# A change to a kernel

A Trainium2 kernel in raw Bass. Each change is traced through the code before it is run; then its result is given, and at the end why.

## The inputs

From the reference program:

~~~python
kernel_name = 'mk_perceiver_d1_seqx_r8_4521a3'
~~~

The reference program's inputs, by name, type and shape:

~~~text
x: float32 [1, 128, 512]
ctx_4096: float32 [1, 2048, 512]
L0_xattn_Wq: float32 [512, 4096]
L0_xattn_Wk: float32 [512, 1024]
L0_xattn_Wv: float32 [512, 1024]
L0_xattn_Wo: float32 [4096, 512]
L0_xattn_q_norm_w: float32 [128]
L0_xattn_k_norm_w: float32 [128]
L0_attn_in_proj_w: float32 [10304, 512]
L0_attn_conv_weight: float32 [6144, 4]
L0_attn_conv_bias: float32 [6144]
L0_attn_dt_bias: float32 [64]
L0_attn_A_log: float32 [64]
L0_attn_D: float32 [64]
L0_attn_norm_weight: float32 [4096]
L0_attn_out_proj_w: float32 [512, 4096]
L0_ffn_weight: float32 [512, 512]
L0_ffn_bias: float32 [512]
L0_ffn_lora_A: float32 [3, 16, 512]
L0_ffn_lora_B: float32 [3, 512, 16]
L0_ffn_lora_start_indices: int32 [4]
~~~

## The kernel

This version passes the check below. Parts that the changes do not touch are left out, as marked.

~~~python
from contextlib import ExitStack
import numpy as np
import concourse.bass as bass
from concourse import mybir
F32 = mybir.dt.float32
F32R = mybir.dt.float32r
I32 = mybir.dt.int32
ALU = mybir.AluOpType
ACT = mybir.ActivationFunctionType
AX = mybir.AxisListType
P = 128
Q = 128
CTX = 2048
KV = CTX + Q
DM = 512
DC = DM // P
HD = 128
HEADS, GROUPS = 32, 8
HPG = HEADS // GROUPS
TILES = KV // P
CHUNK = 512
CHUNKS = CTX // CHUNK
PARTS = CHUNKS + 1
SCORE_BANKS = 5
KT_BATCH = 4
KT_BATCHES = -(-TILES // KT_BATCH)
KN_SLOTS = 2 * KT_BATCH
RMS_EPS = 1e-6
MH, MP, MN, MG = 64, 64, 128, 8
MI = MH * MP
GW = MI // MG
GH = MH // MG
CONV = MI + 2 * MG * MN
TAPS = 4
XBC_TILES = CONV // P
X_TILES = MI // P
BLK = 512
XBC_BLKS, GATE_BLKS = CONV // BLK, MI // BLK
TPB = BLK // P
LN_EPS = 1e-5
ADAPTERS, RANK = 3, 16
AR = ADAPTERS * RANK
def perceiver_program(nc, x, ctx_t, wq, wkv, wo, q_norm, k_norm, w_xbc, w_gate, w_dt, conv_w, conv_b,
                      dt_bias, a_log, d_skip, norm_w, w_out, ffn_w, ffn_b, lora_a, lora_b, starts, picks, out):
    st = ExitStack()
    with st:
        def sem(name):
            return st.enter_context(nc.semaphore(name))
        def sb(name, shape, dt=F32):
            return st.enter_context(nc.sbuf_tensor(name, shape, dt))
        ident = sb("ident", [P, P])
        res = sb("res", [P, DM])
# ... lines 53 to 58 left out
        qkw = sb("qkw", [P, 4])
        bank = [st.enter_context(nc.psum_tensor(f"bank{n}", [P, 512], F32)) for n in range(8)]
        at = ExitStack()
        def asb(name, shape, dt=F32):
            return at.enter_context(nc.sbuf_tensor(name, shape, dt))
        kv_hi = asb("kv_hi", [P, DC, KV], F32R)
        kv_lo = asb("kv_lo", [P, DC, KV], F32R)
        kt_hi = asb("kt_hi", [P, KV], F32R)
        kt_lo = asb("kt_lo", [P, KV], F32R)
        v_hi = asb("v_hi", [P, TILES, HD], F32R)
        v_lo = asb("v_lo", [P, TILES, HD], F32R)
        probs = asb("probs", [P, HPG, KV])
        wkv_raw = asb("wkv_raw", [P, DC, 2 * HD])
        wkv_hi = asb("wkv_hi", [P, DC, 2 * HD], F32R)
        wkv_lo = asb("wkv_lo", [P, DC, 2 * HD], F32R)
        wx_raw = asb("wx_raw", [P, 4, DM])
        wx_hi = asb("wx_hi", [P, 4, DM], F32R)
        wx_lo = asb("wx_lo", [P, 4, DM], F32R)
        qt_hi = asb("qt_hi", [P, HPG * Q], F32R)
        qt_lo = asb("qt_lo", [P, HPG * Q], F32R)
        q_raw = asb("q_raw", [P, HPG, HD])
        q_tmp = asb("q_tmp", [P, HPG, HD])
        pt_hi = [asb(f"pt_hi{n}", [P, HPG * Q], F32R) for n in range(2)]
        pt_lo = [asb(f"pt_lo{n}", [P, HPG * Q], F32R) for n in range(2)]
        o_hi = asb("o_hi", [P, HPG * Q], F32R)
        o_lo = asb("o_lo", [P, HPG * Q], F32R)
        kn = asb("kn", [P, KN_SLOTS, HD])
# ... lines 86 to 92 left out
        part_max = asb("part_max", [P, HPG, PARTS])
        neg_max = asb("neg_max", [P, HPG])
        part_sum = asb("part_sum", [P, HPG, PARTS])
        row_sum = asb("row_sum", [P, HPG])
        inv_sum = asb("inv_sum", [P, HPG])
# ... lines 98 to 110 left out
        after = sb("after", [P, P])
# ... lines 112 to 141 left out
        wkv_in = sem("wkv_in")
# ... lines 143 to 152 left out
        wkv_hi_ok = sem("wkv_hi_ok")
# ... lines 154 to 156 left out
        last_scores = sem("last_scores")
        scores = sem("scores")
        part_max_ok = sem("part_max_ok")
        max_ok = sem("max_ok")
        exp_ok = sem("exp_ok")
# ... lines 162 to 164 left out
        q_raw_ok = sem("q_raw_ok")
# ... lines 166 to 170 left out
        qt_ok = sem("qt_ok")
        qt_hi_ok = sem("qt_hi_ok")
        qt_lo_ok = sem("qt_lo_ok")
        kv_done = sem("kv_done")
        k_ms_ok = sem("k_ms_ok")
        k_rs_ok = sem("k_rs_ok")
        kn_ok = sem("kn_ok")
        v_hi_ok = sem("v_hi_ok")
        v_lo_ok = sem("v_lo_ok")
        k_tp = sem("k_tp")
        kt_hi_ok = sem("kt_hi_ok")
        kt_lo_ok = sem("kt_lo_ok")
        p_tp = sem("p_tp")
        pt_hi_ok = sem("pt_hi_ok")
        pt_lo_ok = sem("pt_lo_ok")
        pv_done = sem("pv_done")
        o_hi_ok = sem("o_hi_ok")
        o_lo_ok = sem("o_lo_ok")
        wo_done = sem("wo_done")
        res_ok = sem("res_ok")
# ... lines 191 to 231 left out
        LOOPED = GROUPS - 1
        SMALL2, FFN_LOADS = 7, 6
        N_BLKS = XBC_BLKS + GATE_BLKS
        W_OUT_AT = N_BLKS % 8
        N_SC = HPG * CHUNKS
        N_EX = HPG * PARTS
        PIECE = 512
        block = st.enter_context(nc.Block())
        def kv_bank(j):
            return bank[2 + j % 3]
        def batch_tiles(b):
            return range(KT_BATCH * b, min(KT_BATCH * b + KT_BATCH, TILES))
        @block.sync
        def _(sp):
            sp.dma_start(res[:, :], x).then_inc(x_in, 16)
            sp.dma_start(qkw[:, 0:1], q_norm).then_inc(small_in, 16)
            sp.dma_start(qkw[:, 1:2], k_norm).then_inc(small_in, 16)
            sp.dma_start(wkv_raw[:, :, :], wkv[0]).then_inc(wkv_in, 16)
            for n in range(CHUNKS):
                sp.dma_start(probs[:, :, n * CHUNK:(n + 1) * CHUNK], ctx_t[:, :, n * CHUNK:(n + 1) * CHUNK])\
# ... lines 252 to 254 left out
            def load_next_projections(i):
                sp.wait_ge(wkv_ok, i + 1)
                sp.dma_start(wkv_raw[:, :, :], wkv[bass.ds(i + 1, 1)].rearrange("g p c n -> p (g c) n")).then_inc(wkv_in, 16)
                sp.wait_ge(wx_ok, i * 2 + 1)
                sp.dma_start(wx_raw[:, :, :], wq[bass.ds(i + 1, 1)].rearrange("g p c n -> p (g c) n")).then_inc(wx_in, 16)
                sp.wait_ge(wx_ok, i * 2 + 2)
                sp.dma_start(wx_raw[:, :, :], wo[bass.ds(i, 1)].rearrange("g p c n -> p (g c) n")).then_inc(wx_in, 16)
# ... lines 262 to 289 left out
        def _(pool):
            steps = [0]
            def link(ins):
                steps[0] += 1
                ins.then_inc(pool_step, 1)
                pool.wait_ge(pool_step, steps[0])
# ... lines 296 to 303 left out
            def layernorm_root(n):
                pool.wait_ge(ln_var, n)
                nc.gpsimd.tensor_tensor(rstd[:, :], mv[:, 1:2], neghalf[:, 0:1], ALU.pow).then_inc(ln_rs, 1)
            def weights_lo(hi_ready, count, raw, hi, lo, done, cols):
                pool.wait_ge(hi_ready, count)
                r, h, l = (t[:, :, :].rearrange("p c n -> p (c n)") for t in (raw, hi, lo))
                for at_ in range(0, cols, PIECE):
                    s = slice(at_, at_ + PIECE)
                    last = nc.gpsimd.tensor_tensor(l[:, s], r[:, s], h[:, s], ALU.subtract)
                last.then_inc(done, 1)
            def key_root(p, j):
                pool.wait_ge(k_ms_ok, p * TILES + (j + 1))
                nc.gpsimd.tensor_tensor(k_rs[:, j:j + 1], k_ms[:, j:j + 1], rms_eps[:, 0:1], ALU.add).then_inc(k_rs_ok, 1)
                pool.wait_ge(k_rs_ok, p * (2 * TILES) + (2 * j + 1))
                nc.gpsimd.tensor_tensor(k_rs[:, j:j + 1], k_rs[:, j:j + 1], neghalf[:, 0:1], ALU.pow).then_inc(k_rs_ok, 1)
            def query_root(p):
                pool.wait_ge(q_ms_ok, p + 1)
                nc.gpsimd.tensor_tensor(q_rs[:, :], q_ms[:, :], inv_hd[:, :], ALU.mult).then_inc(q_rs_ok, 1)
                pool.wait_ge(q_rs_ok, p * 3 + 1)
                nc.gpsimd.tensor_tensor(q_rs[:, :], q_rs[:, :], rms_eps[:, :], ALU.add).then_inc(q_rs_ok, 1)
                pool.wait_ge(q_rs_ok, p * 3 + 2)
                nc.gpsimd.tensor_tensor(q_rs[:, :], q_rs[:, :], neghalf[:, 0:HPG], ALU.pow).then_inc(q_rs_ok, 1)
# ... lines 326 to 332 left out
            def group(i, more):
                if more:
                    weights_lo(wx_hi_ok, i * 2 + 2, wx_raw, wx_hi, wx_lo, wx_ok, 4 * DM)
                    weights_lo(wkv_hi_ok, i + 2, wkv_raw, wkv_hi, wkv_lo, wkv_ok, DC * 2 * HD)
                    for j in range(TILES):
                        key_root(i + 1, j)
                        if j == 3:
                            query_root(i + 1)
                        if j in (7, 9, 11, 13):
                            k = (j - 7) // 2
                            pool.wait_ge(wx_hi_ok, i * 2 + 3)
                            part = nc.gpsimd.tensor_tensor(wx_lo[:, k, :], wx_raw[:, k, :], wx_hi[:, k, :], ALU.subtract)
                            if k == 3:
                                part.then_inc(wx_ok, 1)
                else:
                    weights_lo(wx_hi_ok, i * 2 + 2, wx_raw, wx_hi, wx_lo, wx_ok, 4 * DM)
# ... lines 349 to 383 left out
        def _(act):
            def hi_part(dst, src, done):
                nc.scalar.activation(dst, src, ACT.Copy).then_inc(done, 1)
            def key_squares(p, j):
                act.wait_ge(kv_done, p * TILES + (j + 1))
                if not (isinstance(p, int) and j == 0):
                    act.wait_ge(k_ms_ok, p * TILES + j)
                nc.scalar.activation(junk[:, :], kv_bank(j)[:, 0:HD], ACT.Square, scale=HD ** -0.5,
                                     accum_out=k_ms[:, j:j + 1]).then_inc(k_ms_ok, 1)
            def values_hi(j):
                hi_part(v_hi[:, j, :], kv_bank(j)[:, HD:2 * HD], v_hi_ok)
            def keys_hi(p, b):
                t = batch_tiles(b)
                act.wait_ge(k_tp, p * KT_BATCHES + (b + 1))
                hi_part(kt_hi[:, t.start * P:t.stop * P], bank[5][:, 0:len(t) * P], kt_hi_ok)
            def queries_raw(p):
                act.wait_ge(q_done, p + 1)
                nc.scalar.activation(q_raw[:, :, :].rearrange("p h d -> p (h d)"), bank[6][:, :], ACT.Copy)\
                    .then_inc(q_raw_ok, 1)
            def queries_hi(p):
                act.wait_ge(qt_ok, p + 1)
                hi_part(qt_hi[:, :], q_tmp[:, :, :].rearrange("p h d -> p (h d)"), qt_hi_ok)
            def exps_hi(i, j):
                act.wait_ge(p_tp, i * TILES + (j + 1))
                if j >= 2:
                    act.wait_ge(pv_done, i * TILES + (j - 1))
                hi_part(pt_hi[j % 2][:, :], bank[(j + 1) % 2][:, :], pt_hi_ok)
            act.wait_ge(ctx_in[0], 16)
            hi_part(kv_hi[:, :, 0:CHUNK], probs[:, :, 0:CHUNK], ctx_hi_ok)
            act.wait_ge(ln_tp, 1)
# ... lines 414 to 428 left out
            def group(i, more):
                for h in range(HPG):
                    act.wait_ge(max_ok, i * HPG + (h + 1))
                    for c in range(PARTS):
                        if c < CHUNKS:
                            src, dst = bank[(CHUNKS * h + c) % SCORE_BANKS][:, :], probs[:, h, c * CHUNK:(c + 1) * CHUNK]
                        else:
                            src, dst = bank[5][:, h * P:(h + 1) * P], probs[:, h, CTX:KV]
                        nc.scalar.activation(dst, src, ACT.Exp, bias=neg_max[:, h:h + 1],
                                             accum_out=part_sum[:, h, c:c + 1]).then_inc(exp_ok, 1)
                if more:
                    queries_raw(i + 1)
                exps_hi(i, 0)
                for j in range(TILES):
                    if j + 1 < TILES:
                        exps_hi(i, j + 1)
                    if j + 1 == TILES:
                        act.wait_ge(pv_done, i * TILES + TILES)
                        hi_part(o_hi[:, :], bank[6][:, :], o_hi_ok)
                    if more:
                        key_squares(i + 1, j)
                        act.wait_ge(pv_done, i * TILES + (j + 1))
                        values_hi(j)
                        if j == 8:
                            queries_hi(i + 1)
                        if j >= 6 and (j - 6) % KT_BATCH == 0 and j < 15:
                            keys_hi(i + 1, (j - 6) // KT_BATCH)
                if more:
                    keys_hi(i + 1, 3)
                    keys_hi(i + 1, 4)
# ... lines 459 to 461 left out
            act.wait_ge(ln_tp, 2)
            nc.scalar.activation(xnt[:, :, :].rearrange("p c n -> p (c n)"), bank[0][:, :], ACT.Copy).then_inc(xnt_ok, 1)
            act.wait_ge(small2_in, 16 * SMALL2)
            nc.scalar.activation(neg_a[:, :], alog[:, :], ACT.Exp).then_inc(sp_act, 1)
# ... lines 466 to 469 left out
            def last_tap(n):
                act.wait_ge(blk_done, n + 1)
                if n >= 2:
                    act.wait_ge(conv_ok, n - 1)
                for t in range(TPB):
                    k = TPB * n + t
                    last = nc.scalar.activation(cacc[n % 2][:, t, :], bank[2 + n % 2][:, t * P:(t + 1) * P], ACT.Identity,
                                                scale=cw[:, k, TAPS - 1:TAPS], bias=cb[:, k:k + 1])
                last.then_inc(tap0_ok, 1)
            def conv_silu(n):
                act.wait_ge(taps_ok, n + 1)
                if n < GATE_BLKS:
                    if n >= 2:
                        act.wait_ge(x_tp, n - 1)
                    dst = xc_t[n % 2][:, :, :]
                else:
                    dst = bc_t[:, TPB * (n - GATE_BLKS):TPB * (n - GATE_BLKS + 1), :]
                nc.scalar.activation(dst, cacc[n % 2][:, :, :], ACT.Silu).then_inc(conv_ok, 1)
            def x_back(n):
                act.wait_ge(x_tp, n + 1)
                nc.scalar.activation(xs[:, n * BLK:(n + 1) * BLK], bank[4 + n % 2][:, :], ACT.Copy).then_inc(xs_ok, 1)
# ... lines 491 to 525 left out
        def _(dve):
            steps = [0]
            def link(ins):
                steps[0] += 1
                ins.then_inc(dve_step, 1)
                dve.wait_ge(dve_step, steps[0])
            def lo_part(dst, src, hi, done):
                nc.vector.tensor_tensor(dst, src, hi, ALU.subtract).then_inc(done, 1)
            def layernorm(n):
                link(nc.vector.bn_stats(stats[:, :], res[:, :]))
                link(nc.vector.bn_aggr(mv[:, :], stats[:, :]))
                nc.vector.tensor_scalar(mv[:, 1:2], mv[:, 1:2], LN_EPS, None, ALU.add).then_inc(ln_var, 1)
                dve.wait_ge(ln_rs, n)
                nc.vector.tensor_scalar(xn[:, :], res[:, :], mv[:, 0:1], rstd[:, 0:1], ALU.subtract, ALU.mult)\
                    .then_inc(ln_out, 1)
            def weights_hi(raw, hi, done):
                nc.vector.tensor_copy(hi[:, :, :], raw[:, :, :]).then_inc(done, 1)
            def keys_normed(p, j):
                dve.wait_ge(k_rs_ok, p * (2 * TILES) + (2 * j + 2))
                if j >= KN_SLOTS:
                    dve.wait_ge(k_tp, p * KT_BATCHES + (j // KT_BATCH - 1))
                nc.vector.tensor_scalar(kn[:, j % KN_SLOTS, :], kv_bank(j)[:, 0:HD], k_rs[:, j:j + 1], None, ALU.mult)\
                    .then_inc(kn_ok, 1)
            def values_lo(p, j):
                dve.wait_ge(v_hi_ok, p * TILES + (j + 1))
                lo_part(v_lo[:, j, :], kv_bank(j)[:, HD:2 * HD], v_hi[:, j, :], v_lo_ok)
            def keys_lo(p, b):
                t = batch_tiles(b)
                s = slice(t.start * P, t.stop * P)
                dve.wait_ge(kt_hi_ok, p * KT_BATCHES + (b + 1))
                lo_part(kt_lo[:, s], bank[5][:, 0:len(t) * P], kt_hi[:, s], kt_lo_ok)
            def queries_squares(p):
                dve.wait_ge(q_raw_ok, p + 1)
                nc.vector.tensor_tensor(q_tmp[:, :, :], q_raw[:, :, :], q_raw[:, :, :], ALU.mult).then_inc(q_sq_ok, 1)
                dve.wait_ge(q_sq_ok, p + 1)
                nc.vector.tensor_reduce(q_ms[:, :], q_tmp[:, :, :], AX.X, ALU.add).then_inc(q_ms_ok, 1)
            def queries_normed(p):
                dve.wait_ge(q_rs_ok, p * 3 + 3)
                nc.vector.tensor_tensor(q_tmp[:, :, :], q_raw[:, :, :], q_rs[:, :].unsqueeze(2).broadcast_to([P, HPG, HD]),
                                        ALU.mult).then_inc(qn_ok, 1)
            def queries_weighted(p):
                dve.wait_ge(q_tp, p + 1)
                nc.vector.tensor_scalar(q_tmp[:, :, :].rearrange("p h d -> p (h d)"), bank[7][:, :], qkw[:, 2:3], None,
                                        ALU.mult).then_inc(qt_ok, 1)
            def queries_lo(p):
                dve.wait_ge(qt_hi_ok, p + 1)
                lo_part(qt_lo[:, :], q_tmp[:, :, :].rearrange("p h d -> p (h d)"), qt_hi[:, :], qt_lo_ok)
            def exps_lo(i, j):
                dve.wait_ge(pt_hi_ok, i * TILES + (j + 1))
                lo_part(pt_lo[j % 2][:, :], bank[(j + 1) % 2][:, :], pt_hi[j % 2][:, :], pt_lo_ok)
            dve.sem_inc(res_ok, 1)
            dve.wait_ge(x_in, 16)
            dve.wait_ge(const_ok, 5)
            layernorm(1)
            dve.wait_ge(small_in, 32)
            link(nc.vector.tensor_scalar(qkw[:, 2:3], qkw[:, 0:1], qkw[:, 1:2], float(HD) ** -0.5, ALU.mult, ALU.mult))
            dve.wait_ge(wkv_in, 16)
            weights_hi(wkv_raw, wkv_hi, wkv_hi_ok)
            dve.wait_ge(xt_hi_ok, 1)
# ... lines 585 to 606 left out
            keys_normed(0, TILES - 1)
            keys_lo(0, 3)
            keys_lo(0, 4)
            def group(i, more):
                if more:
                    dve.wait_ge(wx_in, i * 32 + 32)
                    dve.wait_ge(q_done, i + 1)
                    dve.wait_ge(wo_done, i * HPG + 1)
                    weights_hi(wx_raw, wx_hi, wx_hi_ok)
                    dve.wait_ge(wkv_in, i * 16 + 32)
                    dve.wait_ge(kv_done, i * TILES + TILES)
                    weights_hi(wkv_raw, wkv_hi, wkv_hi_ok)
                dve.wait_ge(last_scores, i + 1)
                nc.vector.tensor_reduce(part_max[:, :, CHUNKS], bank[5][:, :].rearrange("p (h n) -> p h n", h=HPG),
                                        AX.X, ALU.max).then_inc(part_max_ok, 1)
                for h in range(HPG):
                    for c in range(CHUNKS):
                        n = CHUNKS * h + c
                        dve.wait_ge(scores, i * N_SC + (n + 1))
                        nc.vector.tensor_reduce(part_max[:, h, c:c + 1], bank[n % SCORE_BANKS][:, :], AX.X, ALU.max)\
                            .then_inc(part_max_ok, 1)
                    dve.wait_ge(part_max_ok, i * (N_SC + 1) + (CHUNKS * (h + 1) + 1))
                    nc.vector.tensor_reduce(neg_max[:, h:h + 1], part_max[:, h, :], AX.X, ALU.max, negate=True)\
                        .then_inc(max_ok, 1)
                exps_lo(i, 0)
                for j in range(TILES):
                    if j + 1 < TILES:
                        exps_lo(i, j + 1)
                    if j == 1:
                        dve.wait_ge(exp_ok, i * N_EX + N_EX)
                        nc.vector.tensor_reduce(row_sum[:, :], part_sum[:, :, :], AX.X, ALU.add).then_inc(sum_ok, 1)
                        dve.wait_ge(sum_ok, i + 1)
                        nc.vector.reciprocal(inv_sum[:, :], row_sum[:, :]).then_inc(inv_ok, 1)
                    if more and j >= 1:
                        keys_normed(i + 1, j - 1)
                    if j + 1 == TILES:
                        dve.wait_ge(o_hi_ok, i + 1)
                        lo_part(o_lo[:, :], bank[6][:, :], o_hi[:, :], o_lo_ok)
                    if more:
                        values_lo(i + 1, j)
                        if j == 2:
                            queries_squares(i + 1)
                        if j == 4:
                            queries_normed(i + 1)
                        if j == 7:
                            queries_weighted(i + 1)
                        if j == 9:
                            queries_lo(i + 1)
                        if j >= 6 and (j - 6) % KT_BATCH == 0 and j < 15:
                            keys_lo(i + 1, (j - 6) // KT_BATCH)
                    if j == 6:
                        if more:
                            dve.wait_ge(q_done, i + 2)
                            dve.wait_ge(wx_in, i * 32 + 48)
                        else:
                            dve.wait_ge(wo_done, i * HPG + 1)
                            dve.wait_ge(wx_in, i * 32 + 32)
                        weights_hi(wx_raw, wx_hi, wx_hi_ok)
                if more:
                    keys_normed(i + 1, TILES - 1)
                    keys_lo(i + 1, 3)
                for h in range(HPG):
                    dve.wait_ge(wo_done, i * HPG + (h + 2))
                    dve.wait_ge(res_ok, i * HPG + (h + 1))
                    if h == 0:
                        dve.wait_ge(inv_ok, i + 1)
                    nc.vector.scalar_tensor_tensor(out=res[:, :], in0=bank[7 - h % 2][:, :], scalar=inv_sum[:, h:h + 1],
                                                   in1=res[:, :], op0=ALU.mult, op1=ALU.add).then_inc(res_ok, 1)
                if more:
                    keys_lo(i + 1, 4)
            with dve.Fori(0, LOOPED) as i:
                group(i, True)
            group(LOOPED, False)
            dve.wait_ge(res_ok, HPG * GROUPS + 1)
            layernorm(2)
            dve.wait_ge(small2_in, 16 * SMALL2)
            dve.wait_ge(dt_done, 1)
            X, NA, E, U, L, T = (sp_t[:, k, :] for k in range(6))
# ... lines 685 to 722 left out
            def segments(g):
                if g >= 2:
                    dve.wait_ge(seg_done, 2 * (g - 1))
                nc.vector.tensor_tensor(seg[g % 2][:, :, :], a_dt[:, g * GH:(g + 1) * GH].unsqueeze(2).broadcast_to([P, GH, P]),
                                        after[:, :].unsqueeze(1).broadcast_to([P, GH, P]), ALU.mult).then_inc(seg_ok, 1)
# ... lines 728 to 766 left out
        def _(pe):
            def split_product(dst, a_hi, a_lo, b_hi, b_lo, start, stop):
                nc.tensor.matmul(dst, a_hi, b_hi, start=start, stop=False)
                nc.tensor.matmul(dst, a_hi, b_lo, start=False, stop=False)
                return nc.tensor.matmul(dst, a_lo, b_hi, start=False, stop=stop)
            def rows_transposed(n):
                pe.wait_ge(ln_out, n)
                for c in range(DC):
                    last = nc.tensor.transpose(bank[0][:, c * P:(c + 1) * P], xn[:, c * P:(c + 1) * P], ident[:, :])
                last.then_inc(ln_tp, 1)
            def queries():
                for c in range(DC):
                    last = split_product(bank[6][:, :], kv_hi[:, c, CTX:KV], kv_lo[:, c, CTX:KV], wx_hi[:, c, :], wx_lo[:, c, :],
                                         c == 0, c == DC - 1)
                last.then_inc(q_done, 1)
            def queries_transposed(p):
                pe.wait_ge(qn_ok, p + 1)
                for h in range(HPG):
                    last = nc.tensor.transpose(bank[7][:, h * P:(h + 1) * P], q_tmp[:, h, :], ident[:, :])
                last.then_inc(q_tp, 1)
            def keys_values(p, j):
                if j >= 3:
                    pe.wait_ge(v_lo_ok, p * TILES + (j - 2))
                    pe.wait_ge(kn_ok, p * TILES + (j - 2))
                t = slice(j * P, (j + 1) * P)
                for c in range(DC):
                    last = split_product(kv_bank(j)[:, 0:2 * HD], kv_hi[:, c, t], kv_lo[:, c, t], wkv_hi[:, c, :], wkv_lo[:, c, :],
                                         c == 0, c == DC - 1)
                last.then_inc(kv_done, 1)
            def keys_transposed(p, b):
                t = batch_tiles(b)
                pe.wait_ge(kn_ok, p * TILES + t.stop)
                if b >= 1:
                    pe.wait_ge(kt_lo_ok, p * KT_BATCHES + b)
                for k, j in enumerate(t):
                    last = nc.tensor.transpose(bank[5][:, k * P:(k + 1) * P], kn[:, j % KN_SLOTS, :], ident[:, :])
                last.then_inc(k_tp, 1)
            pe.sem_inc(wo_done, 1)
            pe.wait_ge(const_ok, 5)
# ... lines 806 to 821 left out
                    keys_transposed(0, (j - 6) // KT_BATCH)
            keys_transposed(0, 3)
            keys_transposed(0, 4)
            def group(i, more):
                def exps_transposed(j):
                    if j == 0:
                        pe.wait_ge(exp_ok, i * N_EX + (3 * PARTS + 1))
                    elif j == 1:
                        pe.wait_ge(exp_ok, i * N_EX + N_EX)
                    if j >= 2:
                        pe.wait_ge(pt_lo_ok, i * TILES + (j - 1))
                    for h in range(HPG):
                        last = nc.tensor.transpose(bank[(j + 1) % 2][:, h * P:(h + 1) * P], probs[:, h, j * P:(j + 1) * P],
                                                   ident[:, :])
                    last.then_inc(p_tp, 1)
                pe.wait_ge(qt_lo_ok, i + 1)
                pe.wait_ge(kt_lo_ok, i * KT_BATCHES + KT_BATCHES)
                for h in range(HPG):
                    s = slice(h * P, (h + 1) * P)
                    last = split_product(bank[5][:, s], qt_hi[:, s], qt_lo[:, s], kt_hi[:, CTX:KV], kt_lo[:, CTX:KV], True, True)
                last.then_inc(last_scores, 1)
                pe.wait_ge(v_lo_ok, i * TILES + TILES)
                for h in range(HPG):
                    s = slice(h * P, (h + 1) * P)
                    for c in range(CHUNKS):
                        n = CHUNKS * h + c
                        if n >= SCORE_BANKS:
                            m = n - SCORE_BANKS
                            pe.wait_ge(exp_ok, i * N_EX + (m // CHUNKS * PARTS + m % CHUNKS + 1))
                        k = slice(c * CHUNK, (c + 1) * CHUNK)
                        split_product(bank[n % SCORE_BANKS][:, :], qt_hi[:, s], qt_lo[:, s], kt_hi[:, k], kt_lo[:, k], True, True)\
                            .then_inc(scores, 1)
                if more:
                    pe.wait_ge(res_ok, i * HPG + 1)
                    pe.wait_ge(wx_ok, i * 2 + 2)
                    queries()
                    pe.wait_ge(wkv_ok, i + 2)
                    pe.wait_ge(exp_ok, i * N_EX + (3 * PARTS + 1))
                    keys_values(i + 1, 0)
                exps_transposed(0)
                exps_transposed(1)
                for j in range(TILES):
                    if 1 <= j < TILES - 1:
                        exps_transposed(j + 1)
                    if more and j in (6, 10, 14):
                        keys_transposed(i + 1, (j - 6) // KT_BATCH)
                    if more and j == 6:
                        queries_transposed(i + 1)
                    pe.wait_ge(pt_lo_ok, i * TILES + (j + 1))
                    if j == 0 and more:
                        pe.wait_ge(q_raw_ok, i + 2)
                    if j == 0 and not more:
                        pe.wait_ge(res_ok, i * HPG + 1)
                    split_product(bank[6][:, :], v_hi[:, j, :], v_lo[:, j, :], pt_hi[j % 2][:, :], pt_lo[j % 2][:, :],
                                  j == 0, j == TILES - 1).then_inc(pv_done, 1)
                    if more and j < TILES - 2:
                        keys_values(i + 1, j + 1)
                if more:
                    keys_values(i + 1, TILES - 1)
                    keys_transposed(i + 1, 3)
                pe.wait_ge(wx_ok, i * 2 + (3 if more else 2))
                pe.wait_ge(o_lo_ok, i + 1)
                if more:
                    pe.wait_ge(qt_ok, i + 2)
                for h in range(HPG):
                    s = slice(h * P, (h + 1) * P)
                    if h >= 2:
                        pe.wait_ge(res_ok, i * HPG + h)
                    split_product(bank[7 - h % 2][:, :], o_hi[:, s], o_lo[:, s], wx_hi[:, h, :], wx_lo[:, h, :], True, True)\
                        .then_inc(wo_done, 1)
                if more:
                    keys_transposed(i + 1, 4)
            with pe.Fori(0, LOOPED) as i:
                group(i, True)
            group(LOOPED, False)
            def product(dst, lhs, rhs):
                for c in range(DC):
                    last = nc.tensor.matmul(dst, lhs(c), rhs(c), start=c == 0, stop=c == DC - 1)
                return last
# ... lines 901 to 904 left out
            def x_transposed(n):
                pe.wait_ge(conv_ok, n + 1)
                if n >= 2:
                    pe.wait_ge(xs_ok, n - 1)
                for t in range(TPB):
                    last = nc.tensor.transpose(bank[4 + n % 2][:, t * P:(t + 1) * P], xc_t[n % 2][:, t, :], ident[:, :])
                last.then_inc(x_tp, 1)
# ... lines 912 to 984 left out
def kernel(**inputs):
    from concourse import bacc
    from concourse.bass_utils import run_bass_kernel_spmd
    def a(name):
        return np.asarray(inputs[name])
    def chunks(m):
        return np.ascontiguousarray(m.reshape(-1, P, m.shape[1]).transpose(1, 0, 2))
    def column_blocks(m, width):
        return np.ascontiguousarray(m.reshape(m.shape[0] // P, P, -1, width).transpose(2, 1, 0, 3))
# ... lines 994 to 1022 left out
    for name, v in arrays.items():
        given[f"in_{name}"] = np.ascontiguousarray(v)
        args.append(nc.dram_tensor(f"in_{name}", v.shape, mybir.dt.from_np(v.dtype), kind="ExternalInput").ap())
    args.append(nc.dram_tensor("layer_out", (Q, DM), F32, kind="ExternalOutput").ap())
# ... lines 1027 to 1030 left out
~~~

## The check

Each version is built for the chip and then run in the instruction-level simulator with its race detector on. The run must end, and the outputs must be finite and agree with the reference within bounds. A version can fail by a data race, a semaphore race, a deadlock, NaN or inf, wrong values, a read of memory that it has not written, or a refusal by the build. The simulator fills memory that was never written with NaN and refuses most reads of bytes that still belong to an earlier tile. The race detector takes semaphore waits and drains, with what follows from them, as order. Queue order serves between TensorE's matmuls and transposes, except in the row-tile case below; on another engine it does not order a compute instruction's write after an earlier compute instruction's read, whatever the distance. It also counts as data races, when nothing orders them, two engines on one PSUM bank and 32-partition quadrant, reads included; two matmuls from different row tiles of one tiling mode into one bank and quadrant; and two Pool instructions in which different Q7 cores both read or both write the same 16 partitions, the cores being counted from each operand's start partition. A wait on an engine's compute instruction covers its earlier compute instructions. Most reads of SBUF or PSUM bytes last written under another tensor's name are refused, padding included.

## Change 1, to the kernel above

~~~diff
--- before.py
+++ after.py
@@ -21,7 +21,7 @@
 CHUNK = 512
 CHUNKS = CTX // CHUNK
 PARTS = CHUNKS + 1
-SCORE_BANKS = 5
+SCORE_BANKS = 7
 KT_BATCH = 4
 KT_BATCHES = -(-TILES // KT_BATCH)
 KN_SLOTS = 2 * KT_BATCH
@@ -237,8 +237,15 @@
         N_EX = HPG * PARTS
         PIECE = 512
         block = st.enter_context(nc.Block())
+        q_bank, out_bank, key_bank = bank[2], bank[6], bank[7]
+        def exp_bank(j):
+            return bank[j % 2]
         def kv_bank(j):
-            return bank[2 + j % 3]
+            return bank[3 + j % 3]
+        def wo_bank(h):
+            return bank[5 + h % 2]
+        def exps_before(n):
+            return n // CHUNKS * PARTS + n % CHUNKS + 1
         def batch_tiles(b):
             return range(KT_BATCH * b, min(KT_BATCH * b + KT_BATCH, TILES))
         @block.sync
@@ -336,7 +343,7 @@
                     weights_lo(wkv_hi_ok, i + 2, wkv_raw, wkv_hi, wkv_lo, wkv_ok, DC * 2 * HD)
                     for j in range(TILES):
                         key_root(i + 1, j)
-                        if j == 3:
+                        if j == 2:
                             query_root(i + 1)
                         if j in (7, 9, 11, 13):
                             k = (j - 7) // 2
@@ -395,10 +402,10 @@
             def keys_hi(p, b):
                 t = batch_tiles(b)
                 act.wait_ge(k_tp, p * KT_BATCHES + (b + 1))
-                hi_part(kt_hi[:, t.start * P:t.stop * P], bank[5][:, 0:len(t) * P], kt_hi_ok)
+                hi_part(kt_hi[:, t.start * P:t.stop * P], key_bank[:, 0:len(t) * P], kt_hi_ok)
             def queries_raw(p):
                 act.wait_ge(q_done, p + 1)
-                nc.scalar.activation(q_raw[:, :, :].rearrange("p h d -> p (h d)"), bank[6][:, :], ACT.Copy)\
+                nc.scalar.activation(q_raw[:, :, :].rearrange("p h d -> p (h d)"), q_bank[:, :], ACT.Copy)\
                     .then_inc(q_raw_ok, 1)
             def queries_hi(p):
                 act.wait_ge(qt_ok, p + 1)
@@ -407,7 +414,7 @@
                 act.wait_ge(p_tp, i * TILES + (j + 1))
                 if j >= 2:
                     act.wait_ge(pv_done, i * TILES + (j - 1))
-                hi_part(pt_hi[j % 2][:, :], bank[(j + 1) % 2][:, :], pt_hi_ok)
+                hi_part(pt_hi[j % 2][:, :], exp_bank(j)[:, :], pt_hi_ok)
             act.wait_ge(ctx_in[0], 16)
             hi_part(kv_hi[:, :, 0:CHUNK], probs[:, :, 0:CHUNK], ctx_hi_ok)
             act.wait_ge(ln_tp, 1)
@@ -433,26 +440,28 @@
                         if c < CHUNKS:
                             src, dst = bank[(CHUNKS * h + c) % SCORE_BANKS][:, :], probs[:, h, c * CHUNK:(c + 1) * CHUNK]
                         else:
-                            src, dst = bank[5][:, h * P:(h + 1) * P], probs[:, h, CTX:KV]
+                            src, dst = key_bank[:, h * P:(h + 1) * P], probs[:, h, CTX:KV]
                         nc.scalar.activation(dst, src, ACT.Exp, bias=neg_max[:, h:h + 1],
                                              accum_out=part_sum[:, h, c:c + 1]).then_inc(exp_ok, 1)
                 if more:
                     queries_raw(i + 1)
                 exps_hi(i, 0)
+                if more:
+                    key_squares(i + 1, 0)
                 for j in range(TILES):
                     if j + 1 < TILES:
                         exps_hi(i, j + 1)
+                        if more:
+                            key_squares(i + 1, j + 1)
+                    act.wait_ge(pv_done, i * TILES + (j + 1))
                     if j + 1 == TILES:
-                        act.wait_ge(pv_done, i * TILES + TILES)
-                        hi_part(o_hi[:, :], bank[6][:, :], o_hi_ok)
+                        hi_part(o_hi[:, :], out_bank[:, :], o_hi_ok)
                     if more:
-                        key_squares(i + 1, j)
-                        act.wait_ge(pv_done, i * TILES + (j + 1))
                         values_hi(j)
-                        if j == 8:
+                        if j == 7:
                             queries_hi(i + 1)
-                        if j >= 6 and (j - 6) % KT_BATCH == 0 and j < 15:
-                            keys_hi(i + 1, (j - 6) // KT_BATCH)
+                        if j in (5, 9, 13):
+                            keys_hi(i + 1, (j - 5) // KT_BATCH)
                 if more:
                     keys_hi(i + 1, 3)
                     keys_hi(i + 1, 4)
@@ -553,7 +562,7 @@
                 t = batch_tiles(b)
                 s = slice(t.start * P, t.stop * P)
                 dve.wait_ge(kt_hi_ok, p * KT_BATCHES + (b + 1))
-                lo_part(kt_lo[:, s], bank[5][:, 0:len(t) * P], kt_hi[:, s], kt_lo_ok)
+                lo_part(kt_lo[:, s], key_bank[:, 0:len(t) * P], kt_hi[:, s], kt_lo_ok)
             def queries_squares(p):
                 dve.wait_ge(q_raw_ok, p + 1)
                 nc.vector.tensor_tensor(q_tmp[:, :, :], q_raw[:, :, :], q_raw[:, :, :], ALU.mult).then_inc(q_sq_ok, 1)
@@ -565,14 +574,14 @@
                                         ALU.mult).then_inc(qn_ok, 1)
             def queries_weighted(p):
                 dve.wait_ge(q_tp, p + 1)
-                nc.vector.tensor_scalar(q_tmp[:, :, :].rearrange("p h d -> p (h d)"), bank[7][:, :], qkw[:, 2:3], None,
+                nc.vector.tensor_scalar(q_tmp[:, :, :].rearrange("p h d -> p (h d)"), q_bank[:, :], qkw[:, 2:3], None,
                                         ALU.mult).then_inc(qt_ok, 1)
             def queries_lo(p):
                 dve.wait_ge(qt_hi_ok, p + 1)
                 lo_part(qt_lo[:, :], q_tmp[:, :, :].rearrange("p h d -> p (h d)"), qt_hi[:, :], qt_lo_ok)
             def exps_lo(i, j):
                 dve.wait_ge(pt_hi_ok, i * TILES + (j + 1))
-                lo_part(pt_lo[j % 2][:, :], bank[(j + 1) % 2][:, :], pt_hi[j % 2][:, :], pt_lo_ok)
+                lo_part(pt_lo[j % 2][:, :], exp_bank(j)[:, :], pt_hi[j % 2][:, :], pt_lo_ok)
             dve.sem_inc(res_ok, 1)
             dve.wait_ge(x_in, 16)
             dve.wait_ge(const_ok, 5)
@@ -607,54 +616,62 @@
             keys_normed(0, TILES - 1)
             keys_lo(0, 3)
             keys_lo(0, 4)
+            def chunk_maximum(i, n):
+                dve.wait_ge(scores, i * N_SC + (n + 1))
+                nc.vector.tensor_reduce(part_max[:, n // CHUNKS, n % CHUNKS:n % CHUNKS + 1], bank[n % SCORE_BANKS][:, :],
+                                        AX.X, ALU.max).then_inc(part_max_ok, 1)
+            def latents_maxima(i):
+                dve.wait_ge(last_scores, i + 1)
+                nc.vector.tensor_reduce(part_max[:, :, CHUNKS], key_bank[:, :].rearrange("p (h n) -> p h n", h=HPG),
+                                        AX.X, ALU.max).then_inc(part_max_ok, 1)
+            def head_maximum(i, h):
+                dve.wait_ge(part_max_ok, i * (N_SC + 1) + (CHUNKS * (h + 1) + 1))
+                nc.vector.tensor_reduce(neg_max[:, h:h + 1], part_max[:, h, :], AX.X, ALU.max, negate=True)\
+                    .then_inc(max_ok, 1)
+            for c in range(CHUNKS):
+                chunk_maximum(0, c)
+            latents_maxima(0)
+            head_maximum(0, 0)
             def group(i, more):
                 if more:
                     dve.wait_ge(wx_in, i * 32 + 32)
                     dve.wait_ge(q_done, i + 1)
                     dve.wait_ge(wo_done, i * HPG + 1)
                     weights_hi(wx_raw, wx_hi, wx_hi_ok)
-                    dve.wait_ge(wkv_in, i * 16 + 32)
-                    dve.wait_ge(kv_done, i * TILES + TILES)
-                    weights_hi(wkv_raw, wkv_hi, wkv_hi_ok)
-                dve.wait_ge(last_scores, i + 1)
-                nc.vector.tensor_reduce(part_max[:, :, CHUNKS], bank[5][:, :].rearrange("p (h n) -> p h n", h=HPG),
-                                        AX.X, ALU.max).then_inc(part_max_ok, 1)
-                for h in range(HPG):
+                for h in range(1, HPG):
                     for c in range(CHUNKS):
-                        n = CHUNKS * h + c
-                        dve.wait_ge(scores, i * N_SC + (n + 1))
-                        nc.vector.tensor_reduce(part_max[:, h, c:c + 1], bank[n % SCORE_BANKS][:, :], AX.X, ALU.max)\
-                            .then_inc(part_max_ok, 1)
-                    dve.wait_ge(part_max_ok, i * (N_SC + 1) + (CHUNKS * (h + 1) + 1))
-                    nc.vector.tensor_reduce(neg_max[:, h:h + 1], part_max[:, h, :], AX.X, ALU.max, negate=True)\
-                        .then_inc(max_ok, 1)
+                        chunk_maximum(i, CHUNKS * h + c)
+                    head_maximum(i, h)
+                    if h == 1 and more:
+                        dve.wait_ge(wkv_in, i * 16 + 32)
+                        dve.wait_ge(kv_done, i * TILES + TILES)
+                        weights_hi(wkv_raw, wkv_hi, wkv_hi_ok)
                 exps_lo(i, 0)
                 for j in range(TILES):
                     if j + 1 < TILES:
                         exps_lo(i, j + 1)
-                    if j == 1:
+                    if j == 2:
                         dve.wait_ge(exp_ok, i * N_EX + N_EX)
                         nc.vector.tensor_reduce(row_sum[:, :], part_sum[:, :, :], AX.X, ALU.add).then_inc(sum_ok, 1)
                         dve.wait_ge(sum_ok, i + 1)
                         nc.vector.reciprocal(inv_sum[:, :], row_sum[:, :]).then_inc(inv_ok, 1)
-                    if more and j >= 1:
-                        keys_normed(i + 1, j - 1)
                     if j + 1 == TILES:
                         dve.wait_ge(o_hi_ok, i + 1)
-                        lo_part(o_lo[:, :], bank[6][:, :], o_hi[:, :], o_lo_ok)
+                        lo_part(o_lo[:, :], out_bank[:, :], o_hi[:, :], o_lo_ok)
                     if more:
                         values_lo(i + 1, j)
-                        if j == 2:
+                        keys_normed(i + 1, j)
+                        if j == 1:
                             queries_squares(i + 1)
-                        if j == 4:
+                        if j == 3:
                             queries_normed(i + 1)
-                        if j == 7:
+                        if j == 6:
                             queries_weighted(i + 1)
-                        if j == 9:
+                        if j == 8:
                             queries_lo(i + 1)
-                        if j >= 6 and (j - 6) % KT_BATCH == 0 and j < 15:
-                            keys_lo(i + 1, (j - 6) // KT_BATCH)
-                    if j == 6:
+                        if j in (5, 9, 13):
+                            keys_lo(i + 1, (j - 5) // KT_BATCH)
+                    if j == 7:
                         if more:
                             dve.wait_ge(q_done, i + 2)
                             dve.wait_ge(wx_in, i * 32 + 48)
@@ -663,17 +680,20 @@
                             dve.wait_ge(wx_in, i * 32 + 32)
                         weights_hi(wx_raw, wx_hi, wx_hi_ok)
                 if more:
-                    keys_normed(i + 1, TILES - 1)
                     keys_lo(i + 1, 3)
+                    for c in range(CHUNKS - 1):
+                        chunk_maximum(i + 1, c)
+                    keys_lo(i + 1, 4)
+                    chunk_maximum(i + 1, CHUNKS - 1)
+                    latents_maxima(i + 1)
+                    head_maximum(i + 1, 0)
                 for h in range(HPG):
                     dve.wait_ge(wo_done, i * HPG + (h + 2))
                     dve.wait_ge(res_ok, i * HPG + (h + 1))
                     if h == 0:
                         dve.wait_ge(inv_ok, i + 1)
-                    nc.vector.scalar_tensor_tensor(out=res[:, :], in0=bank[7 - h % 2][:, :], scalar=inv_sum[:, h:h + 1],
+                    nc.vector.scalar_tensor_tensor(out=res[:, :], in0=wo_bank(h)[:, :], scalar=inv_sum[:, h:h + 1],
                                                    in1=res[:, :], op0=ALU.mult, op1=ALU.add).then_inc(res_ok, 1)
-                if more:
-                    keys_lo(i + 1, 4)
             with dve.Fori(0, LOOPED) as i:
                 group(i, True)
             group(LOOPED, False)
@@ -776,13 +796,13 @@
                 last.then_inc(ln_tp, 1)
             def queries():
                 for c in range(DC):
-                    last = split_product(bank[6][:, :], kv_hi[:, c, CTX:KV], kv_lo[:, c, CTX:KV], wx_hi[:, c, :], wx_lo[:, c, :],
+                    last = split_product(q_bank[:, :], kv_hi[:, c, CTX:KV], kv_lo[:, c, CTX:KV], wx_hi[:, c, :], wx_lo[:, c, :],
                                          c == 0, c == DC - 1)
                 last.then_inc(q_done, 1)
             def queries_transposed(p):
                 pe.wait_ge(qn_ok, p + 1)
                 for h in range(HPG):
-                    last = nc.tensor.transpose(bank[7][:, h * P:(h + 1) * P], q_tmp[:, h, :], ident[:, :])
+                    last = nc.tensor.transpose(q_bank[:, h * P:(h + 1) * P], q_tmp[:, h, :], ident[:, :])
                 last.then_inc(q_tp, 1)
             def keys_values(p, j):
                 if j >= 3:
@@ -799,7 +819,7 @@
                 if b >= 1:
                     pe.wait_ge(kt_lo_ok, p * KT_BATCHES + b)
                 for k, j in enumerate(t):
-                    last = nc.tensor.transpose(bank[5][:, k * P:(k + 1) * P], kn[:, j % KN_SLOTS, :], ident[:, :])
+                    last = nc.tensor.transpose(key_bank[:, k * P:(k + 1) * P], kn[:, j % KN_SLOTS, :], ident[:, :])
                 last.then_inc(k_tp, 1)
             pe.sem_inc(wo_done, 1)
             pe.wait_ge(const_ok, 5)
@@ -822,75 +842,87 @@
                     keys_transposed(0, (j - 6) // KT_BATCH)
             keys_transposed(0, 3)
             keys_transposed(0, 4)
+            def chunk_scores(i, n):
+                h, c = n // CHUNKS, n % CHUNKS
+                s, k = slice(h * P, (h + 1) * P), slice(c * CHUNK, (c + 1) * CHUNK)
+                split_product(bank[n % SCORE_BANKS][:, :], qt_hi[:, s], qt_lo[:, s], kt_hi[:, k], kt_lo[:, k], True, True)\
+                    .then_inc(scores, 1)
+            def latents_scores(p):
+                pe.wait_ge(kt_lo_ok, p * KT_BATCHES + KT_BATCHES)
+                for h in range(HPG):
+                    s = slice(h * P, (h + 1) * P)
+                    last = split_product(key_bank[:, s], qt_hi[:, s], qt_lo[:, s], kt_hi[:, CTX:KV], kt_lo[:, CTX:KV], True, True)
+                last.then_inc(last_scores, 1)
+            pe.wait_ge(qt_lo_ok, 1)
+            pe.wait_ge(kt_lo_ok, CHUNKS)
+            pe.wait_ge(v_lo_ok, TILES - 1)
+            for c in range(CHUNKS):
+                chunk_scores(0, c)
+            latents_scores(0)
             def group(i, more):
                 def exps_transposed(j):
                     if j == 0:
-                        pe.wait_ge(exp_ok, i * N_EX + (3 * PARTS + 1))
+                        pe.wait_ge(exp_ok, i * N_EX + exps_before(14))
                     elif j == 1:
+                        pe.wait_ge(exp_ok, i * N_EX + exps_before(15))
+                    elif j == 2:
                         pe.wait_ge(exp_ok, i * N_EX + N_EX)
                     if j >= 2:
                         pe.wait_ge(pt_lo_ok, i * TILES + (j - 1))
                     for h in range(HPG):
-                        last = nc.tensor.transpose(bank[(j + 1) % 2][:, h * P:(h + 1) * P], probs[:, h, j * P:(j + 1) * P],
+                        last = nc.tensor.transpose(exp_bank(j)[:, h * P:(h + 1) * P], probs[:, h, j * P:(j + 1) * P],
                                                    ident[:, :])
                     last.then_inc(p_tp, 1)
-                pe.wait_ge(qt_lo_ok, i + 1)
-                pe.wait_ge(kt_lo_ok, i * KT_BATCHES + KT_BATCHES)
-                for h in range(HPG):
-                    s = slice(h * P, (h + 1) * P)
-                    last = split_product(bank[5][:, s], qt_hi[:, s], qt_lo[:, s], kt_hi[:, CTX:KV], kt_lo[:, CTX:KV], True, True)
-                last.then_inc(last_scores, 1)
-                pe.wait_ge(v_lo_ok, i * TILES + TILES)
-                for h in range(HPG):
-                    s = slice(h * P, (h + 1) * P)
-                    for c in range(CHUNKS):
-                        n = CHUNKS * h + c
-                        if n >= SCORE_BANKS:
-                            m = n - SCORE_BANKS
-                            pe.wait_ge(exp_ok, i * N_EX + (m // CHUNKS * PARTS + m % CHUNKS + 1))
-                        k = slice(c * CHUNK, (c + 1) * CHUNK)
-                        split_product(bank[n % SCORE_BANKS][:, :], qt_hi[:, s], qt_lo[:, s], kt_hi[:, k], kt_lo[:, k], True, True)\
-                            .then_inc(scores, 1)
+                for n in range(CHUNKS, N_SC):
+                    if n == 4:
+                        pe.wait_ge(v_lo_ok, i * TILES + TILES)
+                        pe.wait_ge(kn_ok, i * TILES + TILES)
+                    elif n == 5:
+                        pe.wait_ge(res_ok, i * HPG + 1)
+                    elif n >= SCORE_BANKS:
+                        pe.wait_ge(exp_ok, i * N_EX + exps_before(n - SCORE_BANKS))
+                    chunk_scores(i, n)
                 if more:
-                    pe.wait_ge(res_ok, i * HPG + 1)
                     pe.wait_ge(wx_ok, i * 2 + 2)
+                    pe.wait_ge(exp_ok, i * N_EX + exps_before(9))
                     queries()
                     pe.wait_ge(wkv_ok, i + 2)
-                    pe.wait_ge(exp_ok, i * N_EX + (3 * PARTS + 1))
+                    pe.wait_ge(exp_ok, i * N_EX + exps_before(10))
                     keys_values(i + 1, 0)
+                    pe.wait_ge(exp_ok, i * N_EX + exps_before(11))
+                    keys_values(i + 1, 1)
                 exps_transposed(0)
                 exps_transposed(1)
                 for j in range(TILES):
                     if 1 <= j < TILES - 1:
                         exps_transposed(j + 1)
-                    if more and j in (6, 10, 14):
-                        keys_transposed(i + 1, (j - 6) // KT_BATCH)
-                    if more and j == 6:
+                    if more and j in (5, 9, 13):
+                        keys_transposed(i + 1, (j - 5) // KT_BATCH)
+                    if more and j == 5:
                         queries_transposed(i + 1)
                     pe.wait_ge(pt_lo_ok, i * TILES + (j + 1))
-                    if j == 0 and more:
-                        pe.wait_ge(q_raw_ok, i + 2)
-                    if j == 0 and not more:
-                        pe.wait_ge(res_ok, i * HPG + 1)
-                    split_product(bank[6][:, :], v_hi[:, j, :], v_lo[:, j, :], pt_hi[j % 2][:, :], pt_lo[j % 2][:, :],
+                    split_product(out_bank[:, :], v_hi[:, j, :], v_lo[:, j, :], pt_hi[j % 2][:, :], pt_lo[j % 2][:, :],
                                   j == 0, j == TILES - 1).then_inc(pv_done, 1)
-                    if more and j < TILES - 2:
-                        keys_values(i + 1, j + 1)
+                    if more and j + 2 < TILES:
+                        keys_values(i + 1, j + 2)
                 if more:
-                    keys_values(i + 1, TILES - 1)
                     keys_transposed(i + 1, 3)
+                    pe.wait_ge(qt_lo_ok, i + 2)
+                    for c in range(CHUNKS):
+                        if c == 3:
+                            keys_transposed(i + 1, 4)
+                            pe.wait_ge(v_lo_ok, i * TILES + (2 * TILES - 1))
+                            pe.wait_ge(kn_ok, i * TILES + (2 * TILES - 1))
+                        chunk_scores(i + 1, c)
+                    latents_scores(i + 1)
                 pe.wait_ge(wx_ok, i * 2 + (3 if more else 2))
                 pe.wait_ge(o_lo_ok, i + 1)
-                if more:
-                    pe.wait_ge(qt_ok, i + 2)
                 for h in range(HPG):
                     s = slice(h * P, (h + 1) * P)
                     if h >= 2:
                         pe.wait_ge(res_ok, i * HPG + h)
-                    split_product(bank[7 - h % 2][:, :], o_hi[:, s], o_lo[:, s], wx_hi[:, h, :], wx_lo[:, h, :], True, True)\
+                    split_product(wo_bank(h)[:, :], o_hi[:, s], o_lo[:, s], wx_hi[:, h, :], wx_lo[:, h, :], True, True)\
                         .then_inc(wo_done, 1)
-                if more:
-                    keys_transposed(i + 1, 4)
             with pe.Fori(0, LOOPED) as i:
                 group(i, True)
             group(LOOPED, False)
~~~

### Trace

1. Hunks in diff order, no judgement.
 - `SCORE_BANKS` 5 to 7: score n goes to bank n % 7.
 - New names: `q_bank` = 2, `out_bank` = 6, `key_bank` = 7, `exp_bank(j)` = j % 2, `wo_bank(h)` = 5 + h % 2, and `exps_before(n)`; `kv_bank(j)` goes from 2 + j % 3 to 3 + j % 3.
 - Pool: `query_root` after key 2.
 - ACT: renamed banks; `key_squares` one tile earlier; `pv_done` waited each j; `queries_hi` at 7; `keys_hi` at 5, 9, 13.
 - DVE: head 0's maxima for group i+1 move to the end of group i, with a prologue for group 0; `wkv_hi` after head 1; `keys_normed(j)` after `values_lo(j)`; query steps one trip earlier; weights at j = 7.
 - PE: scores 0..3 and latents of i+1 at the end of group i; scores 4..15 at the start; `keys_values` two tiles ahead; `q_raw_ok` and `qt_ok` waits removed.

2. Score banks inside a group. Scores 0..6 use banks 0..6, 7..13 banks 0..6 again, 14 and 15 banks 0 and 1. `pe.wait_ge(exp_ok, i * N_EX + exps_before(n - SCORE_BANKS))`: n = 7 waits for 1, n = 11 for exps_before(4) = 6, n = 15 for exps_before(8) = 11. ACT counts 5 per head, so 6 is head 1, chunk 0. Each Exp follows `max_ok` of its head, so DVE's read of that bank is over too. Could this lock? Value 6 needs head 1's maximum, hence scores 4..7, all issued before 11. Value 11 needs scores up to 11, issued before 15. No cycle.

3. First uses of banks 4, 5, 6 by scores 4..6. Bank 4 last held key tile 16 (16 % 3 = 1): closed by `v_lo_ok` and `kn_ok` at i*17 + 17. Banks 5 and 6 last held the wo products; `res_ok` at i*4 + 1 counts the initial 1 plus four per past group, so all residual reads are over.

4. Scores 0..3 of i+1, at the end of group i. Banks 0 and 1 were exp banks of tiles 16 and 15: PE waited `pt_lo_ok` up to 17, and `exps_lo` follows `exps_hi`. Bank 2: `qt_lo_ok, i + 2` comes after `queries_weighted`. Bank 3 held tile 15 (15 % 3 = 0): `v_lo_ok` and `kn_ok` at i*17 + 33 = (i+1)*17 + 16 cover tile 15. Operands: chunks 0..2 need key batches 0..2, and `keys_transposed(i + 1, 3)` waited `kt_lo_ok` p*5 + 3. Chunk 3 needs batch 3, and `keys_transposed(i + 1, 4)` waits p*5 + 4. The latents wait p*5 + 5, which also frees bank 7.

5. Reuse after the scores. `queries()` into bank 2, whose last score is 9: exps_before(9) = 12, waited. Tile 0 into bank 3, score 10: 13, waited. Tile 1 into bank 4, score 11: 14, waited. Tile 2 goes into bank 5, score 12, count 16, and out_bank 6 held score 13, count 17. Is either unwaited? `exps_transposed(0)` has waited exps_before(14) = 18 before both. `exps_transposed(1)` waits 19 for bank 1. Probabilities of tiles 0 and 1 need head 3, chunk 0, count 16; tile 16 needs all 20, waited at j = 2. Bank 7 is rewritten at j = 5, after those 20.

6. The key pipeline. PE: kv0, kv1, T0, T1, pv0, kv2, T2, pv1, kv3. `keys_values(j + 2)` waits `v_lo_ok` and `kn_ok` for tile j-1, which is its bank's former tenant. ACT: `exps_hi(0)`, squares 0, `exps_hi(1)`, squares 1, pv 1, `values_hi(0)`. DVE: `exps_lo(0)`, `exps_lo(1)`, `values_lo(0)`, `keys_normed(0)`. At j = 1, kv3 needs `values_lo(0)`, which needs pv0, already issued. At a middle trip j = 9, kv11 needs tile 8, whose `values_hi` needs pv8, already issued. The last is kv16 at j = 14, read by squares 16 at ACT's j = 15. No cycle.
 Can ACT and DVE read one kv bank together? `values_lo(j)` waits `v_hi_ok` j+1, which follows `key_squares(j)` on ACT; `keys_normed(j)` now follows `values_lo(j)`. For tiles up to 13, ACT's next read of that bank is tile j+3, behind kv(j+3). The PSUM page of the Trainium skill makes reads of one bank and quadrant by two engines a collision; these are separated.

7. Key batches. PE j = 5 needs `kn_ok` 4: DVE trip 3. j = 9 needs 8 (trip 7) and `kt_lo_ok` 1 (trip 5). j = 13 needs 12 and `kt_lo_ok` 2 (trip 9). Slots: `keys_normed` of 8, 12, 16 waits `k_tp` 1, 2, 3, from PE trips 5, 9, 13. Batch 3 needs tile 15 and `keys_lo` 2 (trip 13). All come earlier. At the end DVE does `keys_lo` 3, maxima 0..2, `keys_lo` 4, maximum 3, latents; PE does scores 0..2, transposes batch 4 after `keys_lo` 3, score 3, then waits for `keys_lo` 4. The orders match.

8. Queries. Squares at DVE trip 1 need `q_raw_ok`, which ACT gives before `exps_hi(0)`. Pool's `query_root` waits only for trip 1, which needs key roots 0 and 1, both earlier. Normed at trip 3; PE transposes at 5; weighted at 6; hi at ACT 7; lo at 8. Bank 2 is rewritten by the transposes after `qn_ok`, which descends from `q_raw`, so the removed `q_raw_ok` wait is not missed; out_bank is no longer the query bank. The removed `qt_ok` wait is subsumed by `qt_lo_ok`. `q_tmp` is rewritten in the next group behind `q_raw_ok`, reached through PE after `qt_lo_ok`.

9. Weights. DVE trip 7 waits `q_done` i+2 and `wx_in`; Pool blocks on `wx_hi_ok` i*2+3 only after key root 7, and `keys_normed(7)` needs just that root. `wkv_hi` after head 1 waits `kv_done`, and PE reaches tile 0 of i+1 only after `wkv_ok`. No lock.

10. Same-engine reuse on DVE, where queue order does not order a write after a read. `part_max` of head 0 for i+1 is written after `head_maximum(i, 0)` read it: the chain is `max_ok`, Exp, `exp_ok`, PE, `scores`, DVE. Column 4 is ordered through `last_scores` likewise. `neg_max` column 0: DVE waited for all `exp_ok` at j = 2. `inv_sum` is rewritten after the residual reads: `res_ok`, PE at n = 5, `scores`. `part_sum`: ACT's next write follows a `max_ok` issued after the reduction. Counts: four chunks plus latents is 5 and head 0 waits 5; head 1 waits 9; the total is 17.

11. Output products. Bank 5 last held tile 14, covered by `kn_ok` through 16; bank 6 by `o_lo_ok`. h = 2 waits `res_ok` i*4 + 2, the first residual. In the last group bank 5's last tenant is score 12, exped. ACT's next Exps use banks 0..3 and 7, away from the residual reads. `probs` is overwritten only after `max_ok` that follows PE's scores, hence after the transposes.

12. Prologue. PE's lines before the loop are partly left out. The printed calls give queries 2, keys 3..5, transposed keys 7, disjoint. Scores 0..3 wait `qt_lo_ok`, `kt_lo_ok` 4 and `v_lo_ok` 16; `keys_transposed(0, 4)` has waited `kn_ok` 17. DVE reads group 0's scores after `keys_lo(0, 4)`, in step with PE. The last loop trip, i = 6, prepares group 7, which begins at n = 4.

13. No fault found. The riskiest access is score 3 of the next group into bank 3; it is closed by the `v_lo_ok` and `kn_ok` waits at `2 * TILES - 1`. The remaining doubt is the unseen prologue and tail. The forecast is that the version passes.

Verdict before the run: it passes the check (chance of passing: 89 in 100).

### Result

The version passed the check.

## Why change 1 passed

A near version failed with a data race:

~~~text
PsumBankConflict: PSUM bank conflict (core 0): Activation READ(bank3) and the earlier DVE READ(bank3) both use PSUM bank 3, partitions 0-31, and nothing orders them: the earlier instruction is DVE instruction #82 and engine Activation is only synchronized with DVE instructions through #80.
[cut]
~~~

From that version to this one:

~~~diff
--- before.py
+++ after.py
@@ -656,6 +656,4 @@
                         dve.wait_ge(sum_ok, i + 1)
                         nc.vector.reciprocal(inv_sum[:, :], row_sum[:, :]).then_inc(inv_ok, 1)
-                    if more:
-                        keys_normed(i + 1, j)
                     if j + 1 == TILES:
                         dve.wait_ge(o_hi_ok, i + 1)
@@ -663,4 +661,5 @@
                     if more:
                         values_lo(i + 1, j)
+                        keys_normed(i + 1, j)
                         if j == 1:
                             queries_squares(i + 1)
~~~

The easiest place to break is the pair of DVE reads of one key/value bank. `values_hi(j)` on ACT and `keys_normed(i + 1, j)` on DVE both read `kv_bank(j)`, in different columns. `keys_normed` by itself waits for `k_rs_ok`, which descends only from `key_squares`. `values_hi(j)` comes later on ACT, behind `pv_done`, so that wait does not cover it.

What holds is the call order: `values_lo(i + 1, j)` comes first, and its `dve.wait_ge(v_hi_ok, p * TILES + (j + 1))` makes DVE wait until `values_hi(j)` has read the bank. For tiles up to 13, ACT next touches that bank at tile j+3, after `keys_values` has waited on `v_lo_ok` and `kn_ok`; for the last three tiles it next reads a score there, behind PE's waits on the same two semaphores.

The near version called `keys_normed(i + 1, j)` before `values_lo`. Its message reports an Activation READ and a DVE READ on bank 3 with nothing ordering them. Bank 3 is `kv_bank(0)`; the pair is likely `values_hi(0)` and `keys_normed(i + 1, 0)`, since the message names no call.

The rule comes from the check and the message; the PSUM page agrees that two engines on one bank and quadrant collide, reads included. The starting kernel was protected by a one-trip lag: `keys_normed(i + 1, j - 1)` followed the previous trip's `values_lo`.

On a chip. No chip run of this version is shown, and a pass in the simulator leaves that open.

The trace in hindsight. Step 6 decided it: it asked whether ACT and DVE can read one kv bank together, and closed that with `values_lo(j)` waiting `v_hi_ok` j+1 and `keys_normed(j)` following it. The near version's conflict is what appears when that order is reversed. The counts recompute: exps_before of 9, 10, 11, 14 and 15 is 12, 13, 14, 18 and 19, and 2 * 17 - 1 = 33 covers tile 15 of the next group. Step 12 rested partly on left-out lines of the PE prologue, and step 13 left the unseen prologue and tail as a doubt; the pass settles both for the simulator. Step 13 named score 3 into bank 3 as the riskiest access, whereas the shown near failure was the kv bank read pair.

To carry over. When a DVE read of a PSUM bank is moved earlier in a software pipeline, check that a wait orders it against every ACT read of that bank, not only against the ACT read that produced its operand.
